# A change to a kernel

A Trainium2 kernel in raw Bass. Each change is traced through the code before it is run; then its result is given, and at the end why.

## The inputs

From the reference program:

~~~python
kernel_name = 'mk_seq_postln_d1_jaxref_r8_17b564'
~~~

The reference program's inputs, by name, type and shape:

~~~text
L0_attn_x: float32 [16, 512, 128]
L0_attn_Wz: float32 [128, 256]
L0_attn_Win: float32 [128, 648]
L0_attn_Wzg: float32 [256, 512]
L0_attn_Wout: float32 [512, 128]
L0_attn_dt_bias: float32 [8]
L0_attn_A_log: float32 [8]
L0_attn_D_param: float32 [8]
L0_ffn_P_w: float32 [64, 128]
L0_ffn_U1: float32 [12, 64]
L0_ffn_U2: float32 [12, 64]
L0_ffn_U3: float32 [12, 64]
L0_ffn_W1: float32 [12, 512, 128]
L0_ffn_W2: float32 [12, 128, 512]
L0_ffn_b2: float32 [12, 128]
~~~

## The kernel

This version passes the check below. Parts that the changes do not touch are left out, as marked.

~~~python
from contextlib import ExitStack
import numpy as np
import concourse.bass as bass
from concourse import mybir
F32 = mybir.dt.float32
F32R = mybir.dt.float32r
I32 = mybir.dt.int32
U32 = mybir.dt.uint32
ALU = mybir.AluOpType
ACT = mybir.ActivationFunctionType
AX = mybir.AxisListType
P = 128
D = 128
NB, T = 16, 512
NC = T // P
H, HD, NS = 8, 64, 64
NQ = H // 2
DI = H * HD
DZ = 2 * D
NK = DZ // P
E, TOPK = 12, 3
HID = 512
NH = HID // P
NG = E * D // T
EG = E // NG
# ... lines 26 to 32 stand in the diff
TT = GB * NC
WP = 2 * HID
ROUND = 1.5 * 2.0 ** 23
def tiles_of(g):
    return -(-((TOPK * GROUPS[g] * T + E * (P - 1)) // P) // 4) * 4
TG = max(tiles_of(g) for g in range(GR))
QUADS = [tiles_of(g) // 4 for g in range(GR)]
TILE0 = [sum(tiles_of(k) for k in range(g)) for g in range(GR + 1)]
XGL, HST, HBL, XPS, IDX, DWN, XQ = 2, 2, 2, 2, 3, 6, 2
# ... lines 42 to 62 left out
        self.before = [sum(counts[:u]) for u in range(len(counts) + 1)]
# ... lines 64 to 68 left out
def layer_program(nc, x, Wz, Win, Wzg, Wout, dt_bias, A_log, D_param, P_w, U1T, U2T, U3T, W1T, W2T, b2, out):
    ctx = ExitStack()
    with ctx:
        at = {}
        def sb(name, shape, dt=F32):
            at[name] = nc.sbuf_base
            return ctx.enter_context(nc.sbuf_tensor(name, shape, dt))
        def over(name, shape, dt, offset):
            return nc.alloc_sbuf_tensor_at(name, shape, dt, offset=offset)
# ... lines 78 to 84 left out
        wzg_hi, wzg_lo = sb("wzg_hi", [P, NK, DI], F32R), sb("wzg_lo", [P, NK, DI], F32R)
        wbdt = sb("wbdt", [P, NS + H])
        wout = sb("wout", [P, NQ, D])
        router = sb("router", [P, NR * E])
        b2_sb = sb("b2_sb", [E, D])
        ident4, upper = sb("ident4", [P, T]), sb("upper", [P, P])
        ident = ident4[:, 0:P]
# ... lines 92 to 96 left out
        x_in = sb("x_in", [P, NC, D])
# ... lines 98 to 102 left out
        Xd = sb("Xd", [P, NC, DI])
        Wt = sb("Wt", [P, 2, 2 * T])
        S, St = sb("S", [P, NC - 1, NQ * HD]), sb("St", [P, NQ * HD])
        ctd = sb("ctd", [P, 2, T - P])
        yt = sb("yt", [P, T])
        zg = sb("zg", [P, NQ, T])
        rates, BT = zg[:, NQ - 1, :], zg[0:NS, NQ - 2, :]
        pw, ut = zg[0:P_w.shape[0], 0, 0:D], zg[0:P_w.shape[0], 0, D:2 * D]
# ... lines 111 to 115 left out
        silu = Wt[:, 0, :].rearrange("p (k t) -> p k t", k=NK)
        pairs_f = Wt[:, 1, 0:DI]
# ... lines 118 to 146 stand in the diff
        rk, ixs = sb("rk", [P, TOPK, TT]), sb("ixs", [P, TOPK, TT], U32)
        wgt, pos_s = sb("wgt", [P, TOPK, TT]), sb("pos_s", [P, TOPK, TT])
# ... lines 149 to 151 left out
        tab_f, tab = sb("tab_f", [1, TG]), sb("tab", [1, 2, TG], I32)
        arena = sb("arena", [P, 8 * T])
        ring = arena[:, 0:4 * T].rearrange("p (r t) -> p r t", r=4)
        zeros = arena[:, 6 * T:8 * T]
        xgl = [arena[:, i * T:(i + 1) * T].rearrange("p (j d) -> p j d", j=4) for i in range(XGL)]
        hst = [arena[:, (2 + i) * T:(3 + i) * T] for i in range(HST)]
        hbl = [arena[:, (4 + i) * T:(5 + i) * T] for i in range(HBL)]
        acc = [arena[:, (6 + i) * T:(7 + i) * T].rearrange("p (c d) -> p c d", c=NC) for i in range(2)]
        acc_odd = sb("acc_odd", [P, D])
# ... lines 161 to 167 stand in the diff
        turn_bank = ctx.enter_context(nc.psum_tensor("turn_bank", [P, T], F32))
# ... lines 169 to 171 left out
        rb = ctx.enter_context(nc.psum_tensor("row_bank", [P, T], F32))
        prods = {}
        def product(name, n, step=1):
            prods[name] = Product(ctx.enter_context(nc.semaphore(name)), name, [n] * NB, step)
        def group_product(name, counts, step=1):
            prods[name] = Product(ctx.enter_context(nc.semaphore(name)), name, counts, step)
        for name, n in dict(
# ... lines 179 to 185 left out
            gelu=NC, ps_tg=NC, g_hi=NC, g_lo=NC, ps_y=NC * NG, comb=NC * (E + 1), ln2_v=7, ln2_s=2, o=1,
# ... lines 187 to 192 stand in the diff
            run_v=[n - 1 for n in GROUPS], ps_cnt=[1] * GR, pos_v=[12] * GR, pos=[1] * GR, tab_v=[3] * GR, tab=[1] * GR,
            scaled=[n * NC * TOPK for n in GROUPS], ps_tx=pairs_in, x_hi=pairs_in, x_lo=pairs_in, ps_h=tiles, h_out=tiles,
        ).items():
            group_product(name, counts)
        sems = {n: ctx.enter_context(nc.semaphore("set_" + n)) for n in
                ("mix_w", "win", "wbdt", "small", "decay_par", "ring0", "ring1", "ring2", "ring3",
                 "w_hi", "w_lo0", "w_lo1", "masks", "cast", "chain", "chain_d", "alog", "ps_r", "router", "pad", "zero_set", "zeroed",
                 "xgl0", "xgl1", "hst0", "hst1", "hbl0", "hbl1", "xps0", "xps1", "accl0", "accl1", "ost0", "ost1", "xst0")}
        waited = {}
        def wait(eng, name, b, k=None):
            p = prods[name]
            v = p.value(b, k)
            seen = waited.setdefault(id(eng), {})
            if v <= 0 or seen.get(name, 0) >= v:
                return
            seen[name] = v
            eng.wait_ge(p.sem, v)
        def landed(eng, name, n, size, each=1):
            if n < 0:
                return
            slot = f"{name}{n % size}"
            v = 16 * each * (n // size + 1)
            seen = waited.setdefault(id(eng), {})
            if seen.get(slot, 0) >= v:
                return
            seen[slot] = v
            eng.wait_ge(sems[slot], v)
        def alone(eng):
            eng.nop(nofuse=True)
        def sig(name, ins):
            p = prods[name]
            p.done += 1
            ins.then_inc(p.sem, p.step)
# ... lines 226 to 229 left out
        def mm3(ps, pairs, start=True, stop=True, before=lambda j: None):
            last = None
            n = len(pairs)
            for j, (s_hi, s_lo, m_hi, m_lo) in enumerate(pairs):
                before(j)
                nc.tensor.matmul(ps, s_hi, m_hi, start=start and j == 0, stop=False)
                nc.tensor.matmul(ps, s_hi, m_lo, start=False, stop=False)
                last = nc.tensor.matmul(ps, s_lo, m_hi, start=False, stop=stop and j == n - 1)
            return last
# ... lines 239 to 247 left out
        def bank_of(use):
            return xb[MIX_USE[use] % NX]
        tok = lambda c: slice(c * P, (c + 1) * P)
        PE, DVE, AC, PO, SP = nc.tensor, nc.vector, nc.scalar, nc.gpsimd, nc.sync
        NW = 2 * E
        CASTS = 9 + NC
        RING = 4
# ... lines 255 to 257 left out
        def w_tile(k):
            if k < E:
                return W1T[:, k, :], w1v[:, k, 0, :], w1v[:, k, 1, :], ring[:, k % RING, :]
# ... lines 261 to 266 stand in the diff
                SP.dma_start(st_win, Win[:, :]).then_inc(sems["win"], 16)
                SP.dma_start(st_wz, Wz[:, :]).then_inc(sems["mix_w"], 16)
                SP.dma_start(st_wzg, Wzg.rearrange("(k p) n -> p k n", p=P)).then_inc(sems["mix_w"], 16)
# ... lines 270 to 288 stand in the diff
                for m, v in ((ident4[:, :], 0.0), (upper[:, :], 1.0), (strict, 1.0)):
# ... lines 290 to 293 left out
                PO.memset(ctd[:, 0, 0:P], 0.0).then_inc(sems["masks"], 1)
# ... lines 295 to 319 left out
                DVE.wait_ge(sems["pad"], 1)
# ... lines 321 to 335 left out
                        DVE.tensor_tensor(lo, src, hi.bitcast(F32), ALU.subtract).then_inc(sems["cast"], 1)
# ... lines 337 to 343 left out
                DVE.tensor_tensor(wxd_lo[:, :], st_x, wxd_hi[:, :].bitcast(F32), ALU.subtract).then_inc(sems["cast"], 1)
                DVE.wait_ge(sems["masks"], 18)
                DVE.tensor_copy(strict_r[:, :], strict).then_inc(sems["cast"], 1)
                DVE.tensor_copy(pick[:, :], pick_f[:, :]).then_inc(sems["cast"], 1)
                DVE.tensor_copy(pairs[:, :], pairs_f).then_inc(sems["cast"], 1)
                DVE.tensor_copy(iota_e[:, :], iota_i[:, :]).then_inc(sems["cast"], 1)
                for c in range(NC):
                    DVE.tensor_copy(rows_s[:, tok(c)], ctd[:, 0, 0:P]).then_inc(sems["cast"], 1)
                DVE.wait_ge(sems["cast"], CASTS)
# ... lines 353 to 361 left out
        def router_product(eng):
            if eng is PE:
                PE.wait_ge(sems["small"], 16 * 6)
                PE.wait_ge(sems["pad"], 2)
                PE.matmul(rb[:, 0:NR * E], pw, ut[:, 0:NR * E], start=True, stop=True).then_inc(sems["ps_r"], 1)
            if eng is DVE:
                DVE.wait_ge(sems["ps_r"], 1)
                DVE.tensor_copy(router[:, :], rb[:, 0:NR * E]).then_inc(sems["router"], 1)
        def split_expert_weights(eng, ks):
            for k in ks:
                _, hi, lo, landing = w_tile(k)
# ... lines 373 to 388 stand in the diff
                ps = mix_bank(b, "xT")
# ... lines 390 to 392 left out
            if eng is AC:
                wait(AC, "ps_xT", b)
                wait(AC, "ps_yq", b - 1)
# ... lines 396 to 453 left out
        def mix_bc(eng, b):
# ... lines 455 to 458 left out
            if eng is AC:
                wait(AC, "ps_BC", b)
                wait(AC, "ps_G", b - 1)
                wait(AC, "ctd", b - 1)
# ... lines 463 to 465 left out
                sig("BC", AC.copy(CT[NS:2 * NS, :], bank_of("BC")[NS:2 * NS, :]))
# ... lines 467 to 473 stand in the diff
        def mix_z(eng, b):
            for k in range(NK):
# ... lines 476 to 480 left out
                if eng is AC:
                    wait(AC, "ps_z", b, k + 1)
                    wait(AC, "ps_yq", b - 1)
# ... lines 484 to 486 left out
                    sig("silu", DVE.scalar_tensor_tensor(silu[:, k, :], silu[:, k, :], 1.0, bank_of(f"z{k}")[:, :],
                                                         ALU.add, ALU.mult))
        def mix_silu_split(eng, b):
            for k in range(NK):
                if eng is AC:
                    wait(AC, "silu", b, k + 1)
                    wait(AC, "ps_yq", b - 1)
                    wait(AC, "state", b - 1)
# ... lines 495 to 503 stand in the diff
                if eng is PE:
                    ps = mix_bank(b, f"X{c}")
                    sig("ps_X", mm3(ps[:, :], [(xT_hi[:, tok(c)], xT_lo[:, tok(c)], wx_hi[:, :], wx_lo[:, :])]))
                if eng is DVE:
# ... lines 508 to 515 stand in the diff
                        delta[:, c, :].unsqueeze(2).to_broadcast([P, H, HD]), ALU.mult))
        def mix_zg(eng, b):
            for q in range(NQ):
                if eng is PE:
# ... lines 520 to 534 stand in the diff
        def inner(rows, sl):
            return rows[sl, :].rearrange("p (c t) -> p c t", c=NC)[:, :, 1:P]
        def mix_rates(eng, b):
# ... lines 538 to 579 left out
        def mix_scores(eng, b):
# ... lines 581 to 598 left out
# ... lines 599 to 609 stand in the diff
                        Xde[:, c, :].rearrange("p (h n) -> p h n", h=H), Xd[:, c, :].rearrange("p (h n) -> p h n", h=H),
                        ends[:, c * H:(c + 1) * H].unsqueeze(2).to_broadcast([P, H, HD]), ALU.mult))
        def mix_states(eng, b):
            N = NQ * HD
# ... lines 614 to 658 left out
        def mix_from_start(eng, b, q):
# ... lines 660 to 665 left out
# ... lines 666 to 672 stand in the diff
# ... lines 673 to 693 left out
            if eng is DVE:
                wait(DVE, "ps_yq", b, q + 1)
                wait(DVE, "zg", b, q + 1)
                sig("gated", DVE.tensor_tensor(zg[:, q, :], bank_of(f"y{q}")[:, :], zg[:, q, :], ALU.mult))
        def mix_out(eng, b):
            if eng is PE:
                wait(PE, "gated", b)
                ps = mix_bank(b, "out")
                for c in range(NC):
                    for q in range(NQ):
                        last = PE.matmul(ps[:, tok(c)], zg[:, q, tok(c)], wout[:, q, :], start=(q == 0), stop=(q == NQ - 1))
# ... lines 705 to 712 stand in the diff
# ... lines 713 to 744 left out
        def place(b):
            g = max(k for k in range(GR) if FIRST[k] <= b)
            return g, b - FIRST[g]
# ... lines 748 to 756 stand in the diff
                wait(PE, "x1", b)
                wait(PE, "xb", b - 1)
# ... lines 759 to 769 stand in the diff
            if eng is PE:
                wait(PE, "x1T", b)
                for c in range(NC):
                    last = PE.matmul(rb[:, c * P:c * P + NR * E], x1T[:, tok(c)], router[:, :], start=True, stop=True)
# ... lines 774 to 780 stand in the diff
# ... lines 781 to 784 left out
            if eng is DVE:
# ... lines 786 to 819 left out
                DVE.tensor_tensor(dw2[:, b % DWN, :, :], dw_k[:, 0, 0], dw_k[:, 2, 0], ALU.add)
                wait(DVE, "ps_dwT", b - 1)
                sig("dwr", DVE.tensor_tensor(dwpad[:, :, 0:E], dw_k[:, 0, 1], dw_k[:, 2, 1], ALU.add))
                wait(DVE, "scaled", g - 1, TOPK * NC * (s + 1))
                wait(DVE, "pos", g - 1)
                DVE.tensor_copy(wgt[:, :, mine], wv[:, :, :, 0])
                sig("wgt", DVE.tensor_copy(ixs[:, :, mine], ix[:, :, :].rearrange("p (c r) j -> p j c r", c=NC)[:, 0:TOPK, :, 0]))
# ... lines 827 to 853 left out
                sig("rk", DVE.tensor_reduce(rk[:, :, s * NC:(s + 1) * NC], rk_e[:, :, :, :], AX.X, ALU.add))
# ... lines 855 to 863 left out
        def route_rows(eng, b):
            if eng is PE:
                wait(PE, "dwr", b)
                wait(PE, "rk", b)
                alone(PE)
                for c in range(NC):
                    last = PE.transpose(rb[0:DWROW, tok(c)], dwpad[:, c, :], ident[:, :])
                sig("ps_dwT", last)
            if eng is AC:
                wait(AC, "ps_dwT", b)
                sig("dwT", AC.copy(dwT[:, :], rb[0:DWROW, :]))
        def route_b2(eng, b):
# ... lines 876 to 881 left out
# ... lines 882 to 888 stand in the diff
        def positions(eng, g):
            b = FIRST[g + 1] - 1
            nt = GROUPS[g] * NC
            if eng is PE:
                wait(PE, "run", b)
                wait(PE, "xb", b)
# ... lines 895 to 922 left out
                sig("pos", DVE.tensor_tensor(idx[:, g % IDX, :, 0:nt], pos_s[:, :, 0:nt], rk[:, :, 0:nt], ALU.add))
# ... lines 924 to 929 left out
                sig("tab", DVE.tensor_scalar(tab[:, g % 2, :], tab_f[:, :], float(WP), None, ALU.mult))
        def gathered(eng, g):
            if g >= 0:
                for n in range(FIRST[g + 1] * NC - HBL, FIRST[g + 1] * NC):
# ... lines 934 to 946 stand in the diff
        def scale_x(eng, g, t):
            s = FIRST[g] * NC + t
            if eng is AC:
                if t == 0:
                    wait(AC, "x1", FIRST[g + 1] - 1)
# ... lines 952 to 958 stand in the diff
                if t == 0:
# ... lines 960 to 971 stand in the diff
            if eng is SP:
                if q == 0:
                    for s in range(FIRST[g + 1] * NC - XPS, FIRST[g + 1] * NC):
                        landed(SP, "xps", s, XPS, TOPK)
# ... lines 976 to 982 stand in the diff
                landed(PE, "xgl", n // 2, XGL)
                wait(PE, "x_lo", 0, n - 1)
                for j in range(2):
                    last = PE.transpose(tp[n % 2][:, tok(j)], xgl[n // 2 % XGL][:, 2 * (n % 2) + j, :], ident[:, :])
                sig("ps_tx", last)
        def split_slots(eng, g, p):
            n = 2 * sum(QUADS[:g]) + p
            hi, lo = xq_hi[:, n % XQ, :], xq_lo[:, n % XQ, :]
            if eng is AC:
# ... lines 992 to 994 left out
                else:
                    wait(AC, "ps_h", g - 1, 4 * QUADS[g - 1] + 2 * (p - XQ) + 2 if g else None)
# ... lines 997 to 1000 left out
        def expert_in(eng, g, j):
            n = 2 * sum(QUADS[:g]) + j // 2
# ... lines 1003 to 1008 stand in the diff
# ... lines 1009 to 1012 left out
        def evict_in(eng, g, j):
# ... lines 1014 to 1019 stand in the diff
            v = TILE0[g] + j
            if eng is SP:
                if j == 0:
                    gathered(SP, g - 2)
                wait(SP, "h_out", g, j + 1)
                SP.dma_start(hs[g % 2][j * P:(j + 1) * P, :], hst[v % HST]).then_inc(sems[f"hst{v % HST}"], 16)
        def gather_h(eng, g, t, k):
            n = FIRST[g] * NC + t
            if eng is PO:
# ... lines 1029 to 1031 left out
                if k == 0:
                    if n >= HBL:
# ... lines 1034 to 1040 stand in the diff
            if eng is AC:
                landed(AC, "hbl", n, HBL, TOPK)
                sig("gelu", AC.activation(hbl[n % HBL], hbl[n % HBL], ACT.Gelu))
# ... lines 1044 to 1046 left out
        def turn_hidden(eng, g, t):
            n = FIRST[g] * NC + t
            if eng is PE:
                wait(PE, "gelu", n // NC, n % NC + 1)
                combined(PE, n - 1, 1)
                for k in range(NH):
                    last = PE.transpose(yb[0][:, tok(k)], hbl[n % HBL][:, tok(k)], ident[:, :])
                sig("ps_tg", last)
        def split_hidden(eng, g, t):
            n = FIRST[g] * NC + t
            b, c = divmod(n, NC)
            if eng is AC:
                wait(AC, "ps_tg", b, c + 1)
                if n:
                    wait(AC, "ps_y", (n - 1) // NC, ((n - 1) % NC + 1) * NG)
                sig("g_hi", AC.copy(gt_hi[:, :], yb[0][:, :]))
            if eng is DVE:
                wait(DVE, "g_hi", b, c + 1)
                sig("g_lo", DVE.tensor_tensor(gt_lo[:, :], yb[0][:, :], gt_hi[:, :].bitcast(F32), ALU.subtract))
        def load_acc(eng, b):
            if eng is SP:
                if b == 0:
                    zeroed(SP)
                landed(SP, "ost", b - 2, 2)
                landed(SP, "xst", b, 1)
                SP.dma_start(acc[b % 2], xbs[b].rearrange("(c p) d -> p c d", p=P)).then_inc(sems[f"accl{b % 2}"], 16)
        def expert_out(eng, g, i):
            t, m = divmod(i, NG)
            n = FIRST[g] * NC + t
            b, c = divmod(n, NC)
# ... lines 1077 to 1082 stand in the diff
                                                        for k in range(NH)]))
        def combine(eng, g, i):
# ... lines 1085 to 1108 left out
        def finish_root(eng, b):
            if eng is AC:
                norm_stats(AC, b, "ln2", acc[b % 2])
        def finish(eng, b):
            norm_apply(eng, b, "ln2", acc[b % 2], acc[b % 2], "o", lambda: None)
            if eng is SP:
# ... lines 1115 to 1239 stand in the diff
            mix_X(eng, b, range(NC))
            router_product(eng)
# ... lines 1242 to 1284 stand in the diff
        block = ctx.enter_context(nc.Block())
# ... lines 1286 to 1311 left out
        U1T=lay(np.asarray(L0_ffn_U1).T), U2T=lay(np.asarray(L0_ffn_U2).T), U3T=lay(np.asarray(L0_ffn_U3).T),
        W1T=lay(np.asarray(L0_ffn_W1).transpose(2, 0, 1)),
        W2T=lay(w2.transpose(2, 0, 1).reshape(w2.shape[2], -1)),
        b2=lay(L0_ffn_b2),
# ... lines 1316 to 1322 left out
~~~

## The check

Each version is built for the chip and then run in the instruction-level simulator with its race detector on. The run must end, and the outputs must be finite and agree with the reference within bounds. A version can fail by a data race, a semaphore race, a deadlock, NaN or inf, wrong values, a read of memory that it has not written, or a refusal by the build. The simulator fills memory that was never written with NaN and refuses most reads of bytes that still belong to an earlier tile.

## Change 1, to the kernel above

~~~diff
--- before.py
+++ after.py
@@ -26,7 +26,7 @@
 NR = 3
 DTROW = 64
 DWROW = 32
-GROUPS = (2, 2, 2, 2, 2, 2, 2, 2)
+GROUPS = (1, 2, 2, 2, 2, 2, 2, 2, 1)
 GR = len(GROUPS)
 FIRST = tuple(sum(GROUPS[:g]) for g in range(GR + 1))
 GB = max(GROUPS)
@@ -118,29 +118,29 @@
         strict = Wt[:, 0, 0:P]
         Xde = Wt[:, :, :].rearrange("p a b -> p (a b)")[:, 0:(NC - 1) * DI].rearrange("p (c n) -> p c n", c=NC - 1)
         silu_hi = over("silu_hi", [P, NK, T], F32R, at["S"])
-        silu_lo = [over("silu_lo0", [P, T], F32R, at["ctd"])[:, :], over("silu_lo1", [P, T], F32R, at["yt"])[:, :]]
+        silu_lo = over("silu_lo", [P, NK, T], F32R, at["Wt"])
         x1g = sb("x1g", [P, GB, NC, D])
         x1T = yt[:, :]
         dwT = yt[0:DWROW, :]
-        flat_k = zg[:, 0, 0:TOPK * 2 * NC * E]
+        route_w = Wt[:, 1, :]
+        n_dw, n_mx, n_hot, n_rank = TOPK * 2 * NC * E, NC * NR * 8, TOPK * NC * NR * E, TOPK * NC * E
+        flat_k = route_w[:, 0:n_dw]
         dw_k = flat_k.rearrange("p (k r c e) -> p k r c e", k=TOPK, r=2, c=NC)
         lg = flat_k[:, 0:NC * NR * E].rearrange("p (g e) -> p g e", e=E)
         m01 = flat_k[:, 0:NC * E].rearrange("p (c e) -> p c e", e=E)
-        mx = zg[:, 0, TOPK * 2 * NC * E:TOPK * 2 * NC * E + NC * NR * 8].rearrange("p (g j) -> p g j", j=8)
+        mx = route_w[:, n_dw:n_dw + n_mx].rearrange("p (g j) -> p g j", j=8)
         ix = sb("ix", [P, NC * NR, 8], U32)
-        route_w = Wt[:, 1, :]
-        n_hot = TOPK * NC * NR * E
-        n_rank = TOPK * NC * E
-        hot = zg[:, 1, 0:n_hot].rearrange("p (k g e) -> p k g e", k=TOPK, e=E)
-        rk_e = route_w[:, n_hot:n_hot + n_rank].rearrange("p (k c e) -> p k c e", k=TOPK, c=NC)
-        pos_e = route_w[:, n_hot + n_rank:n_hot + n_rank + TOPK * TT * E].rearrange("p (k t e) -> p k t e", k=TOPK, t=TT)
-        tab_e = route_w[0:1, 0:TG * E].rearrange("p (j e) -> p j e", e=E)
+        route_c = ctd[:, :, :].rearrange("p a b -> p (a b)")
+        hot = route_c[:, 0:n_hot].rearrange("p (k g e) -> p k g e", k=TOPK, e=E)
+        rk_e = route_c[:, n_hot:n_hot + n_rank].rearrange("p (k c e) -> p k c e", k=TOPK, c=NC)
+        pos_e = route_c[:, 0:TOPK * TT * E].rearrange("p (k t e) -> p k t e", k=TOPK, t=TT)
+        tab_e = route_c[0:1, TOPK * TT * E:TOPK * TT * E + TG * E].rearrange("p (j e) -> p j e", e=E)
         em, wall = sb("em", [P, NC * NR, TOPK]), sb("wall", [P, TOPK, NC * NR])
         ssum, srec = sb("ssum", [P, NC * NR]), sb("srec", [P, NC * NR])
         dwpad = sb("dwpad", [P, NC, DWROW])
         dw2 = sb("dw2", [P, DWN, NC, E])
         M, run, run_new = sb("M", [P, NC, E]), sb("run", [P, E]), sb("run_new", [P, E])
-        xbuf = Xd[:, NC - 1, :].rearrange("p (c d) -> p c d", c=NC)
+        xbuf = yt[:, :].rearrange("p (c d) -> p c d", c=NC)
         st6, mv, nrm = sb("st6", [P, NC, 6]), sb("mv", [P, NC, 2]), sb("nrm", [P, 6, NC])
         st6o, mvo, nrmo = sb("st6o", [P, NC, 6]), sb("mvo", [P, NC, 2]), sb("nrmo", [P, 6, NC])
         norm_of = {"ln1": (st6, mv, nrm), "ln2": (st6o, mvo, nrmo)}
@@ -161,7 +161,7 @@
         xps = sb("xps", [P, XPS, TOPK, D])
         xq_hi, xq_lo = sb("xq_hi", [P, XQ, 2 * P], F32R), sb("xq_lo", [P, XQ, 2 * P], F32R)
         gt_hi, gt_lo = sb("gt_hi", [P, T], F32R), sb("gt_lo", [P, T], F32R)
-        xs = nc.dram_tensor("xs", (TG * P, D), F32, kind="Internal").ap()
+        xs = [nc.dram_tensor(f"xs{i}", (TG * P, D), F32, kind="Internal").ap() for i in range(2)]
         hs = [nc.dram_tensor(f"hs{i}", (TG * P, HID), F32, kind="Internal").ap() for i in range(2)]
         xbs = nc.dram_tensor("xbs", (NB, T, D), F32, kind="Internal").ap()
         xb = [ctx.enter_context(nc.psum_tensor(f"mix_bank{n}", [P, T], F32)) for n in range(NX)]
@@ -187,6 +187,7 @@
         ).items():
             product(name, n)
         product("x_in", 1, 16)
+        product("xr", 1, 16)
         pairs_in = [2 * sum(QUADS)]
         tiles = [tiles_of(g) for g in range(GR)]
         for name, counts in dict(
@@ -261,6 +262,12 @@
             kc, g = divmod(k - E, NG)
             cols = slice(g * T, (g + 1) * T)
             return W2T[kc * P:(kc + 1) * P, cols], w2_hi[:, kc, cols], w2_lo[:, kc, cols], ring[:, k % RING, :]
+        def load_expert_weights(k):
+            if k >= RING:
+                SP.wait_ge(sems["w_hi"], k - RING + 1)
+                SP.wait_ge(sems[f"w_lo{k % 2}"], (k - RING) // 2 + 1)
+                SP.wait_ge(sems[f"ring{k % RING}"], 16 * (k // RING))
+            SP.dma_start(ring[:, k % RING, :], w_tile(k)[0]).then_inc(sems[f"ring{k % RING}"], 16)
         def setup(eng):
             if eng is SP:
                 SP.dma_start(x_in[:, :, :], x[0].rearrange("(c p) d -> p c d", p=P)).then_inc(prods["x_in"].sem, 16)
@@ -270,19 +277,14 @@
                 SP.dma_start(bias_b[:, :], dt_bias.partition_broadcast(P)).then_inc(sems["decay_par"], 16)
                 SP.dma_start(neg_a[:, :], A_log.partition_broadcast(P)).then_inc(sems["decay_par"], 16)
                 SP.dma_start(d_b[:, :], D_param.partition_broadcast(P)).then_inc(sems["decay_par"], 16)
-                for k in range(NW):
-                    if k == RING:
-                        SP.dma_start(wout[:, :, :], Wout.rearrange("(q p) n -> p q n", p=P)).then_inc(sems["small"], 16)
-                        SP.dma_start(pw, P_w[:, :]).then_inc(sems["small"], 16)
-                        SP.wait_ge(sems["pad"], 2)
-                        for r, u in enumerate((U1T, U2T, U3T)):
-                            SP.dma_start(ut[:, r * E:(r + 1) * E], u[:, :]).then_inc(sems["small"], 16)
-                        SP.dma_start(b2_sb[:, :], b2[:, :]).then_inc(sems["small"], 16)
-                    if k >= RING:
-                        SP.wait_ge(sems["w_hi"], k - RING + 1)
-                        SP.wait_ge(sems[f"w_lo{k % 2}"], (k - RING) // 2 + 1)
-                        SP.wait_ge(sems[f"ring{k % RING}"], 16 * (k // RING))
-                    SP.dma_start(ring[:, k % RING, :], w_tile(k)[0]).then_inc(sems[f"ring{k % RING}"], 16)
+                SP.dma_start(wout[:, :, :], Wout.rearrange("(q p) n -> p q n", p=P)).then_inc(sems["small"], 16)
+                SP.dma_start(pw, P_w[:, :]).then_inc(sems["small"], 16)
+                SP.wait_ge(sems["pad"], 2)
+                for r, u in enumerate((U1T, U2T, U3T)):
+                    SP.dma_start(ut[:, r * E:(r + 1) * E], u[:, :]).then_inc(sems["small"], 16)
+                SP.dma_start(b2_sb[:, :], b2[:, :]).then_inc(sems["small"], 16)
+                for k in range(RING):
+                    load_expert_weights(k)
             if eng is PO:
                 PO.memset(wbdt[:, :], 0.0).then_inc(sems["pad"], 1)
                 PO.memset(ut, 0.0).then_inc(sems["pad"], 1)
@@ -373,16 +375,15 @@
                 if eng is AC:
                     AC.wait_ge(sems[f"ring{k % RING}"], 16 * (k // RING + 1))
                     AC.copy(hi, landing).then_inc(sems["w_hi"], 1)
+                if eng is SP and k + RING < NW:
+                    load_expert_weights(k + RING)
                 if eng is (PO, DVE)[k % 2]:
                     eng.wait_ge(sems["w_hi"], k + 1)
                     eng.tensor_tensor(lo, landing, hi.bitcast(F32), ALU.subtract).then_inc(sems[f"w_lo{k % 2}"], 1)
-        def expert_weights_ready(eng):
-            if eng in (PE, DVE, AC, SP, PO):
-                eng.wait_ge(sems["w_lo0"], NW // 2)
-                eng.wait_ge(sems["w_lo1"], NW // 2)
-                eng.wait_ge(sems["w_hi"], NW)
-            if eng is PE:
-                eng.wait_ge(sems["router"], 1)
+        def expert_weights_ready(eng, n):
+            eng.wait_ge(sems["w_lo0"], n // 2)
+            eng.wait_ge(sems["w_lo1"], n // 2)
+            eng.wait_ge(sems["w_hi"], n)
         def mix_x(eng, b):
             if eng is PE:
                 wait(PE, "x_in", b)
@@ -467,7 +468,6 @@
         def mix_load_next(eng, b):
             if eng is SP:
                 wait(SP, "ps_xT", b)
-                wait(SP, "x1", b)
                 sig("x_in", SP.dma_start(x_in[:, :, :], x_rows(b + 1)))
         def x_rows(b):
             return x[b].rearrange("(c p) d -> p c d", p=P)
@@ -495,9 +495,7 @@
                     sig("silu_hi", AC.copy(silu_hi[:, k, :], silu[:, k, :]))
                 if eng is PO:
                     wait(PO, "silu_hi", b, k + 1)
-                    wait(PO, "ps_b2", b - 1)
-                    wait(PO, "ps_yq", b - 1)
-                    sig("silu_lo", PO.tensor_tensor(silu_lo[k], silu[:, k, :], silu_hi[:, k, :].bitcast(F32),
+                    sig("silu_lo", PO.tensor_tensor(silu_lo[:, k, :], silu[:, k, :], silu_hi[:, k, :].bitcast(F32),
                                                     ALU.subtract))
         def mix_X(eng, b, cs):
             for c in cs:
@@ -508,8 +506,6 @@
                     wait(DVE, "ps_X", b, c + 1)
                     wait(DVE, "ps_yq", b - 1)
                     wait(DVE, "a_split", b)
-                    if c == NC - 1:
-                        landed(DVE, "xst", b - 1, 1)
                     sig("Xd", DVE.tensor_tensor(
                         Xd[:, c, :].rearrange("p (h n) -> p h n", h=H),
                         bank_of(f"X{c}")[:, :].rearrange("p (h n) -> p h n", h=H),
@@ -520,15 +516,13 @@
                     wait(PE, "silu_lo", b)
                     ps = mix_bank(b, f"zg{q}")
                     w = slice(q * P, (q + 1) * P)
-                    sig("ps_zg", mm3(ps[:, :], [(wzg_hi[:, k, w], wzg_lo[:, k, w], silu_hi[:, k, :], silu_lo[k])
+                    sig("ps_zg", mm3(ps[:, :], [(wzg_hi[:, k, w], wzg_lo[:, k, w], silu_hi[:, k, :], silu_lo[:, k, :])
                                                 for k in range(NK)]))
                 if eng is AC:
                     wait(AC, "ps_zg", b, q + 1)
                     wait(AC, "ps_out", b - 1)
                     wait(AC, "ps_G", b)
                     wait(AC, "cum_lo", b)
-                    wait(AC, "rk", b - 1)
-                    wait(AC, "wgt", b - 1)
                     sig("zg", AC.copy(zg[:, q, :], bank_of(f"zg{q}")[:, :]))
         RATES, RATES_LO = slice(0, H), slice(LOROW, LOROW + H)
         CUM, CUM_LO = slice(DTROW, DTROW + H), slice(DTROW + LOROW, DTROW + LOROW + H)
@@ -599,11 +593,8 @@
             if eng is PO:
                 for c in range(NC - 1):
                     wait(PO, "ends", b)
-                    wait(PO, "rk", b - 1)
                     wait(PO, "wgt", b - 1)
-                    if b and place(b)[1] == 0:
-                        wait(PO, "pos", place(b)[0] - 1)
-                        wait(PO, "tab", place(b)[0] - 1)
+                    wait(PO, "ps_zg", b)
                     wait(PO, "Xd", b, c + 1)
                     wait(PO, "silu_lo", b)
                     sig("Xde", PO.tensor_tensor(
@@ -666,7 +657,10 @@
             if eng is DVE:
                 wait(DVE, "ps_decb", b, q + 1)
                 wait(DVE, "BC", b)
-                wait(DVE, "ps_zg", b)
+                wait(DVE, "rk", b - 1)
+                if b and place(b)[1] == 0:
+                    wait(DVE, "pos", place(b)[0] - 1)
+                    wait(DVE, "tab", place(b)[0] - 1)
                 wait(DVE, "ps_yq", b if q >= 2 else b - 1, q - 1 if q >= 2 else None)
                 sig("ctd", DVE.tensor_tensor(ctd[:, q % 2, :], bank_of(f"decb{q}")[:, 0:cols], CT[:, P:T], ALU.mult))
         def mix_y(eng, b, q):
@@ -705,8 +699,16 @@
                 sig("ps_out", last)
             if eng is DVE:
                 wait(DVE, "ps_out", b)
-                sig("v", DVE.tensor_tensor(x_in[:, :, :], bank_of("out")[:, :].rearrange("p (c d) -> p c d", c=NC),
-                                           x_in[:, :, :], ALU.add))
+                wait(DVE, "xr", b)
+                sig("v", DVE.tensor_tensor(x1g[:, b % GB, :, :], bank_of("out")[:, :].rearrange("p (c d) -> p c d", c=NC),
+                                           x1g[:, b % GB, :, :], ALU.add))
+        def mix_residual(eng, b):
+            if eng is SP:
+                if b >= GB:
+                    wait(SP, "xb", b - GB)
+                    g, s = place(b - GB)
+                    wait(SP, "scaled", g, TOPK * NC * (s + 1))
+                sig("xr", SP.dma_start(x1g[:, b % GB, :, :], x_rows(b)))
         def norm_stats(eng, b, pre, src):
             st6, mv, nrm = norm_of[pre]
             veps, lnv, r0 = (nrm[:, k, :] for k in range(3))
@@ -748,9 +750,8 @@
         def route_norm(eng, b):
             if eng is DVE:
                 wait(DVE, "v", b)
-            norm_stats(eng, b, "ln1", x_in)
-            g, s = place(b)
-            norm_apply(eng, b, "ln1", x_in, x1g[:, s, :, :], "x1", lambda: wait(DVE, "scaled", g - 1, TOPK * NC * (s + 1)))
+            norm_stats(eng, b, "ln1", x1g[:, b % GB, :, :])
+            norm_apply(eng, b, "ln1", x1g[:, b % GB, :, :], x1g[:, b % GB, :, :], "x1", lambda: None)
         def route_transpose(eng, b):
             g, s = place(b)
             if eng is PE:
@@ -759,11 +760,11 @@
                 if s == 0:
                     wait(PE, "pos_v", g - 1, 1)
                 for c in range(NC):
-                    last = PE.transpose(rb[:, tok(c)], x1g[:, s, c, :], ident[:, :])
+                    last = PE.transpose(rb[:, tok(c)], x1g[:, b % GB, c, :], ident[:, :])
                 sig("ps_x1T", last)
             if eng is AC:
                 wait(AC, "ps_x1T", b)
-                wait(AC, "ps_zg", b)
+                landed(AC, "xst", b - 1, 1)
                 sig("x1T", AC.copy(x1T, rb[:, :]))
         def route_logits(eng, b):
             g, s = place(b)
@@ -774,7 +775,7 @@
                 sig("ps_lg", last)
             if eng is AC:
                 wait(AC, "ps_lg", b)
-                wait(AC, "dwr", b - 1)
+                wait(AC, "ps_yq", b)
                 sig("lg", AC.copy(lg[:, :, :].rearrange("p (c r) e -> p c (r e)", c=NC),
                                   rb[:, :].rearrange("p (c n) -> p c n", c=NC)[:, :, 0:NR * E]))
         def route_weights(eng, b):
@@ -882,7 +883,7 @@
             if eng is DVE:
                 wait(DVE, "ps_b2", b)
                 landed(DVE, "xst", b - 1, 1)
-                sig("xb", DVE.tensor_tensor(xbuf[:, :, :], rb[:, :].rearrange("p (c d) -> p c d", c=NC), x1g[:, s, :, :], ALU.add))
+                sig("xb", DVE.tensor_tensor(xbuf[:, :, :], rb[:, :].rearrange("p (c d) -> p c d", c=NC), x1g[:, b % GB, :, :], ALU.add))
             if eng is SP:
                 wait(SP, "xb", b)
                 SP.dma_start(xbs[b].rearrange("(c p) d -> p c d", p=P), xbuf[:, :, :]).then_inc(sems["xst0"], 16)
@@ -934,13 +935,14 @@
                     landed(eng, "hbl", n, HBL, TOPK)
         def slot_of(g, k, t):
             return bass.IndirectOffsetOnAxis(ap=idx[:, g % IDX, k, t:t + 1], axis=0)
-        CLEARS = -(-TG // 8)
+        CLEARS = 2 * -(-TG // 8)
         def clear_slots(eng, n):
             if eng is SP:
                 if n == 0:
                     SP.wait_ge(sems["zero_set"], 1)
-                r0, r1 = n * 8 * P, min((n + 1) * 8 * P, TG * P)
-                SP.dma_start(xs[r0:r1, :].rearrange("(j p) d -> p j d", p=P),
+                to, r0 = xs[n % 2], n // 2 * 8 * P
+                r1 = min(r0 + 8 * P, TG * P)
+                SP.dma_start(to[r0:r1, :].rearrange("(j p) d -> p j d", p=P),
                              zeros[:, 0:r1 - r0].rearrange("p (j d) -> p j d", d=D)).then_inc(sems["zeroed"], 16)
         def zeroed(eng):
             eng.wait_ge(sems["zeroed"], 16 * CLEARS)
@@ -952,7 +954,7 @@
                     wait(AC, "wgt", FIRST[g + 1] - 1)
                 landed(AC, "xps", s - XPS, XPS, TOPK)
                 for k in range(TOPK):
-                    sig("scaled", AC.activation(xps[:, s % XPS, k, :], x1g[:, t // NC, t % NC, :], ACT.Copy, scale=wgt[:, k, t:t + 1]))
+                    sig("scaled", AC.activation(xps[:, s % XPS, k, :], x1g[:, (FIRST[g] + t // NC) % GB, t % NC, :], ACT.Copy, scale=wgt[:, k, t:t + 1]))
         def scatter_x(eng, g, t):
             s = FIRST[g] * NC + t
             if eng is PO:
@@ -960,12 +962,12 @@
                     wait(PO, "pos", g)
                     if g == 0:
                         zeroed(PO)
-                    else:
-                        for q in range(QUADS[g - 1] - XGL, QUADS[g - 1]):
-                            landed(PO, "xgl", sum(QUADS[:g - 1]) + q, XGL)
+                    if g >= 2:
+                        for q in range(QUADS[g - 2] - XGL, QUADS[g - 2]):
+                            landed(PO, "xgl", sum(QUADS[:g - 2]) + q, XGL)
                 wait(PO, "scaled", g, TOPK * (t + 1))
                 for k in range(TOPK):
-                    PO.indirect_dma_start(out=xs[:, :], out_offset=slot_of(g, k, t), in_=xps[:, s % XPS, k, :],
+                    PO.indirect_dma_start(out=xs[g % 2][0:tiles_of(g) * P, :], out_offset=slot_of(g, k, t), in_=xps[:, s % XPS, k, :],
                                           in_offset=None).then_inc(sems[f"xps{s % XPS}"], 16)
         def load_slots(eng, g, q):
             n = sum(QUADS[:g]) + q
@@ -976,7 +978,9 @@
                 if n >= XGL:
                     landed(SP, "xgl", n - XGL, XGL)
                     wait(SP, "ps_tx", 0, 2 * (n - XGL + 1))
-                SP.dma_start(xgl[n % XGL], xs[q * T:(q + 1) * T, :].rearrange("(j p) d -> p j d", p=P)).then_inc(sems[f"xgl{n % XGL}"], 16)
+                if n == 0:
+                    expert_weights_ready(SP, NW)
+                SP.dma_start(xgl[n % XGL], xs[g % 2][q * T:(q + 1) * T, :].rearrange("(j p) d -> p j d", p=P)).then_inc(sems[f"xgl{n % XGL}"], 16)
         def turn_slots(eng, g, p):
             n = 2 * sum(QUADS[:g]) + p
             if eng is PE:
@@ -1003,6 +1007,8 @@
             if eng is PE:
                 if j == 0:
                     wait(PE, "tab", g)
+                    if g == 0:
+                        expert_weights_ready(PE, E)
                 at = PE.value_load(tab[0:1, g % 2, j:j + 1], min_val=0, max_val=(E - 1) * WP)
                 wait(PE, "x_lo", 0, n + 1)
                 wait(PE, "h_out", g - 1 if j == 0 else g, None if j == 0 else j)
@@ -1014,6 +1020,8 @@
             v = TILE0[g] + j
             if eng is AC:
                 wait(AC, "ps_h", g, j + 1)
+                if v == 0:
+                    expert_weights_ready(AC, NW)
                 landed(AC, "hst", v - HST, HST)
                 sig("h_out", AC.copy(hst[v % HST], hbank[:, :]))
         def store_in(eng, g, j):
@@ -1034,7 +1042,7 @@
                         wait(PO, "ps_tg", (n - HBL) // NC, (n - HBL) % NC + 1)
                 else:
                     PO.wait_ge(sems[f"hbl{n % HBL}"], 16 * (TOPK * (n // HBL) + k))
-                PO.indirect_dma_start(out=hbl[n % HBL], out_offset=None, in_=hs[g % 2][:, :], in_offset=slot_of(g, k, t),
+                PO.indirect_dma_start(out=hbl[n % HBL], out_offset=None, in_=hs[g % 2][0:tiles_of(g) * P, :], in_offset=slot_of(g, k, t),
                                       compute_op=ALU.add if k else ALU.bypass).then_inc(sems[f"hbl{n % HBL}"], 16)
         def expert_gelu(eng, g, t):
             n = FIRST[g] * NC + t
@@ -1077,6 +1085,8 @@
             w = slice(m * T, (m + 1) * T)
             if eng is PE:
                 wait(PE, "g_lo", b, c + 1)
+                if n == 0 and m == 0:
+                    expert_weights_ready(PE, NW)
                 if m != 1:
                     combined(PE, *((n - 1, 2) if m == 0 else (n, 0)))
                 sig("ps_y", mm3(yb[(m + 1) % 2][:, :], [(gt_hi[:, tok(k)], gt_lo[:, tok(k)], w2_hi[:, k, w], w2_lo[:, k, w])
@@ -1115,125 +1125,170 @@
                 wait(SP, "o", b)
                 SP.dma_start(out[b].rearrange("(c p) d -> p c d", p=P), acc[b % 2]).then_inc(sems[f"ost{b % 2}"], 16)
         HOOKS = 21
-        XS, LS = 10, 13
-        YS, AHEAD = 18, 12
-        def due(at, span, n):
-            return range(max(0, n * at // span), max(0, min(n, n * (at + 1) // span))) if at < span else range(0)
-        def share(eng, b, i):
-            now = b * HOOKS + i
+        END = NB * HOOKS
+        SCATTERS, FILL = 0.8, 6
+        def plan():
+            at_hook = {}
+            def put(now, what, *args):
+                at_hook.setdefault(now, {}).setdefault(what, []).append(args)
+            tile_hook, job_hook, turn_hook = 0, 0.0, []
             for g in range(GR):
-                at, span, nt = now - FIRST[g + 1] * HOOKS, HOOKS * GROUPS[g], GROUPS[g] * NC
-                dy = at - span - YS
-                d2 = dy + AHEAD
-                jobs = nt * NG
-                if at < 0 or dy > span + 8:
-                    continue
-                j, tiles_in = at - LS, 4 * QUADS[g]
-                if j == -2:
-                    for q in range(XGL):
-                        load_slots(eng, g, q)
-                if j == -1:
-                    turn_slots(eng, g, 0)
-                    split_slots(eng, g, 0)
-                if 0 <= j < tiles_in:
-                    expert_in(eng, g, j)
-                    evict_in(eng, g, j)
-                    p, r = divmod(j, 2)
-                    if r == 0 and p + 1 < 2 * QUADS[g]:
-                        turn_slots(eng, g, p + 1)
-                        split_slots(eng, g, p + 1)
-                        if p % 2 == 0 and p // 2 + XGL < QUADS[g]:
-                            load_slots(eng, g, p // 2 + XGL)
-                    store_in(eng, g, j)
-                for k in reversed(range(TOPK)):
-                    for t in due(d2 - k, span, nt):
-                        if t % NC == 0 and k == 0:
-                            load_acc(eng, FIRST[g] + t // NC)
-                        gather_h(eng, g, t, k)
-                for t in due(d2 - 4, span, nt):
-                    expert_gelu(eng, g, t)
-                for i in due(dy - 4, span, jobs):
-                    if i % (NC * NG) == NC * NG - 1:
-                        finish(eng, FIRST[g] + i // (NC * NG))
-                for i in due(dy - 2, span, jobs):
-                    if i % (NC * NG) == NC * NG - 1:
-                        finish_root(eng, FIRST[g] + i // (NC * NG))
-                if dy == -1 and g == 0:
-                    turn_hidden(eng, 0, 0)
-                    split_hidden(eng, 0, 0)
-                for i in due(dy, span, jobs):
-                    expert_out(eng, g, i)
-                    combine(eng, g, i)
-                    if i % NG == NG - 1 and (i < jobs - 1 or g + 1 < GR):
-                        after = (g, i // NG + 1) if i < jobs - 1 else (g + 1, 0)
-                        turn_hidden(eng, *after)
-                        split_hidden(eng, *after)
-                for t in due(at - 1, XS, nt):
-                    scatter_x(eng, g, t)
-                for t in due(at, XS, nt):
-                    scale_x(eng, g, t)
-            if HOOKS <= now < HOOKS + CLEARS:
-                clear_slots(eng, now - HOOKS)
-        TAIL = 2 * HOOKS * GROUPS[-1] + YS + 8
+                ended, nt = FIRST[g + 1] * HOOKS - 1, GROUPS[g] * NC
+                for t in range(nt):
+                    now = ended + 1 + int(t / SCATTERS)
+                    put(now, "scale", g, t)
+                    put(now + 1, "scatter", g, t)
+                tile_hook = max(tile_hook, now + 3)
+                put(tile_hook - 2, "first_load", g)
+                put(tile_hook - 1, "first_turn", g)
+                for j in range(4 * QUADS[g]):
+                    put(tile_hook, "tile", g, j)
+                    tile_hook += 1
+                ready = tile_hook - 1 + FILL
+                for t in range(nt):
+                    b, c = FIRST[g] + t // NC, t % NC
+                    turn = max(turn_hook[-1][1] if turn_hook else 0, ready)
+                    turn_at = max(turn, ready)
+                    for k in range(TOPK):
+                        put(turn_at - 5 + k, "gather", g, t, k)
+                    if c == 0:
+                        put(turn_at - 5, "acc", b)
+                    put(turn_at - 1, "gelu", g, t)
+                    put(turn_at, "turn", g, t)
+                    job_hook = max(job_hook, turn_at + 1.0)
+                    for m in range(NG):
+                        put(int(job_hook), "job", g, t * NG + m)
+                        last = int(job_hook)
+                        job_hook += HOOKS / (NC * NG) if job_hook < END else 1.0
+                    turn_hook.append((n_of(g, t), last))
+                    if c == NC - 1:
+                        put(last + 2, "root", b)
+                        put(last + 4, "finish", b)
+            for k in range(NW):
+                put(k // 2, "weights", k)
+            for n in range(CLEARS):
+                put(8 + n, "clear", n)
+            return at_hook
+        def n_of(g, t):
+            return FIRST[g] * NC + t
+        PLAN = plan()
+        LAST = max(PLAN)
+        def share(eng, now):
+            todo = PLAN.get(now, {})
+            for g, in todo.get("first_load", ()):
+                for q in range(XGL):
+                    load_slots(eng, g, q)
+            for g, in todo.get("first_turn", ()):
+                turn_slots(eng, g, 0)
+                split_slots(eng, g, 0)
+            for g, j in todo.get("tile", ()):
+                expert_in(eng, g, j)
+                evict_in(eng, g, j)
+                p, r = divmod(j, 2)
+                if r == 0 and p + 1 < 2 * QUADS[g]:
+                    turn_slots(eng, g, p + 1)
+                    split_slots(eng, g, p + 1)
+                    if p % 2 == 0 and p // 2 + XGL < QUADS[g]:
+                        load_slots(eng, g, p // 2 + XGL)
+                store_in(eng, g, j)
+            for b, in todo.get("acc", ()):
+                load_acc(eng, b)
+            for g, t in todo.get("gelu", ()):
+                expert_gelu(eng, g, t)
+            for b, in todo.get("finish", ()):
+                finish(eng, b)
+            for b, in todo.get("root", ()):
+                finish_root(eng, b)
+            for g, i in todo.get("job", ()):
+                expert_out(eng, g, i)
+                combine(eng, g, i)
+            for g, t in todo.get("turn", ()):
+                turn_hidden(eng, g, t)
+                split_hidden(eng, g, t)
+            for g, t, k in todo.get("gather", ()):
+                gather_h(eng, g, t, k)
+            for g, t in todo.get("scatter", ()):
+                scatter_x(eng, g, t)
+            for g, t in todo.get("scale", ()):
+                scale_x(eng, g, t)
+            for k, in todo.get("weights", ()):
+                split_expert_weights(eng, [k])
+            for n, in todo.get("clear", ()):
+                clear_slots(eng, n)
+        def front_x(eng, b):
+            mix_x(eng, b)
+            if b + 1 < NB:
+                mix_load_next(eng, b)
         def body(eng, b):
             more = b + 1 < NB
-            mix_silu_split(eng, b)
-            mix_X(eng, b, range(1, NC))
-            share(eng, b, 0)
-            mix_rates(eng, b)
-            mix_zg(eng, b)
-            share(eng, b, 1)
-            mix_scores(eng, b)
-            share(eng, b, 2)
-            mix_states(eng, b)
-            mix_decay(eng, b, 0)
-            share(eng, b, 3)
+            hook = [b * HOOKS]
+            def tick():
+                share(eng, hook[0])
+                hook[0] += 1
             for q in range(NQ):
                 mix_from_start(eng, b, q)
                 mix_decay(eng, b, 2 * q + 1)
-                share(eng, b, 4 + 2 * q)
+                tick()
                 if q < NQ - 1:
                     mix_decay(eng, b, 2 * q + 2)
                 mix_y(eng, b, q)
-                share(eng, b, 5 + 2 * q)
+                tick()
+            mix_residual(eng, b)
+            if more:
+                front_x(eng, b + 1)
+            tick()
             mix_out(eng, b)
-            share(eng, b, 12)
-            route_norm(eng, b)
-            share(eng, b, 13)
-            if more:
-                mix_load_next(eng, b)
-            route_transpose(eng, b)
-            share(eng, b, 14)
-            route_logits(eng, b)
-            if more:
-                mix_x(eng, b + 1)
-            share(eng, b, 15)
-            route_weights(eng, b)
             if more:
                 mix_dt(eng, b + 1)
                 mix_bc(eng, b + 1)
-            share(eng, b, 16)
-            route_rank(eng, b)
-            share(eng, b, 17)
+            tick()
+            route_norm(eng, b)
             if more:
                 mix_z(eng, b + 1)
+            tick()
+            if more:
+                mix_silu_split(eng, b + 1)
+            tick()
+            route_transpose(eng, b)
+            if more:
+                mix_X(eng, b + 1, [0, 1])
+            tick()
+            route_logits(eng, b)
+            if more:
+                mix_X(eng, b + 1, [2, 3])
+            tick()
+            if more:
+                mix_rates(eng, b + 1)
+            tick()
+            route_weights(eng, b)
+            if more:
+                mix_zg(eng, b + 1)
+            tick()
+            route_rank(eng, b)
+            tick()
+            if more:
+                mix_scores(eng, b + 1)
             route_rows(eng, b)
-            share(eng, b, 18)
+            tick()
             route_b2(eng, b)
-            share(eng, b, 19)
+            tick()
             if more:
-                mix_X(eng, b + 1, [0])
+                mix_states(eng, b + 1)
             if place(b)[1] == GROUPS[place(b)[0]] - 1:
                 positions(eng, place(b)[0])
-            share(eng, b, 20)
-        def first_body(eng, b):
-            mix_x(eng, b)
+            tick()
+            if more:
+                mix_decay(eng, b + 1, 0)
+            tick()
+            assert hook[0] == (b + 1) * HOOKS
+        def first_front(eng, b):
+            front_x(eng, b)
             neg_a_ready(eng)
             if eng is PE:
                 PE.wait_ge(sems["wbdt"], 2)
             mix_dt(eng, b)
             if eng is PE:
-                PE.wait_ge(sems["cast"], 7 + NC)
+                PE.wait_ge(sems["cast"], CASTS)
             mix_bc(eng, b)
             mix_z(eng, b)
             mix_silu_split(eng, b)
@@ -1242,43 +1297,16 @@
             mix_rates(eng, b)
             mix_zg(eng, b)
             mix_scores(eng, b)
-            split_expert_weights(eng, range(0, 4))
             mix_states(eng, b)
             mix_decay(eng, b, 0)
-            k = 4
-            for q in range(NQ):
-                mix_from_start(eng, b, q)
-                mix_decay(eng, b, 2 * q + 1)
-                split_expert_weights(eng, range(k, k + 2))
-                if q < NQ - 1:
-                    mix_decay(eng, b, 2 * q + 2)
-                mix_y(eng, b, q)
-                split_expert_weights(eng, range(k + 2, k + 4))
-                k += 4
-            split_expert_weights(eng, range(k, NW))
-            mix_out(eng, b)
-            expert_weights_ready(eng)
-            route_norm(eng, b)
-            mix_load_next(eng, b)
-            route_transpose(eng, b)
-            route_logits(eng, b)
-            mix_x(eng, b + 1)
-            route_weights(eng, b)
-            mix_dt(eng, b + 1)
-            mix_bc(eng, b + 1)
-            route_rank(eng, b)
-            mix_z(eng, b + 1)
-            route_rows(eng, b)
-            route_b2(eng, b)
-            mix_X(eng, b + 1, [0])
         def program(eng):
             waited[id(eng)] = {}
             setup(eng)
-            first_body(eng, 0)
-            for b in range(1, NB):
+            first_front(eng, 0)
+            for b in range(NB):
                 body(eng, b)
-            for now in range(NB * HOOKS, NB * HOOKS + TAIL):
-                share(eng, now // HOOKS, now % HOOKS)
+            for now in range(END, LAST + 1):
+                share(eng, now)
             if eng is SP:
                 for b in range(NB - 2, NB):
                     landed(SP, "ost", b, 2)
~~~

### Trace

1. The hunks in order.
- GROUPS goes from eight 2s to (1,2,2,2,2,2,2,2,1); GR = 9, GB = 2, FIRST = 0,1,3,5,7,9,11,13,15,16.
- Overlays: silu_lo moves to Wt[:,0,:]; flat_k and mx to Wt[:,1,:]; hot, rk_e, pos_e and tab_e to ctd; xbuf to yt.
- xs becomes two DRAM tensors; a product xr is added.
- Expert weight loads leave setup; expert_weights_ready takes a count and moves to first uses; the router wait goes.
- x_in loses its x1 wait. The residual is loaded into x1g[b % GB] and updated in place.
- Waits on rk, wgt, ps_zg, dwr and xst are moved or dropped.
- CLEARS doubles, scatter waits on g-2, and the indirect DMAs get sliced DRAM operands.
- share becomes a plan by hook, and body is reordered so that xT of b+1 precedes out of b.

2. Overlay sizes. route_w needs n_dw = 3·2·4·12 = 288 and n_mx = 96, so 384 of 1024. In ctd (768 floats), hot is 432 and rk_e 144, ending at 576; pos_e is 0:288 and tab_e ends at 288 + 36·12 = 720. silu_lo is 1024 floats, exactly silu. All fit.

3. silu_lo in place: PO waits `silu_hi` and then subtracts over the same elements. Can Xde overwrite it before PE reads it? Xde now has `wait(PO, "ps_zg", b)`. Closed.

4. lg in Wt[:,1,:]: AC waits `ps_yq` b, so the Wt readers of batch b are finished. The previous dw_k reads precede `wgt` b-1, which Xde(b) waited for before ps_yq(b) could come. After lg(b), Xde(b+1) waits `wgt` b. Whether m01 is read later in route_rank stands in lines left out. hot and rk_e are protected at the next ctd write by `wait(DVE, "rk", b - 1)`, and pos_e and tab_e by pos and tab.

5. BT lies in zg row NQ-2, and mix_bc(b+1) now comes after mix_out(b) in the same hook, behind mix_dt(b+1). Could AC write BT while PE reads zg for out? AC waits `ps_BC` b+1, a PE matmul issued after out(b). The Trainium skill's TensorE page states that matmuls start and complete in program order. Closed.

6. yt holds x1T, dwT and xbuf. The x1T write now has `landed(AC, "xst", b - 1, 1)`, and xb waits ps_b2(b) before overwriting dwT. Any mix-phase writer of yt is not printed.

7. x1g slots: the load for b waits xb(b-2) and the scaled count of that batch. For b = 3, place(1) = (1,0) and the wait is 12 into group 1; scale t = 3 of that group stands at hook 63+3 = 66, while residual(3) is behind hook 70. For b = 4, place(2) = (1,1) and the wait is 24 of group 1's 24. Both are satisfiable. Two xr DMAs are not in flight together, since SP waits xb(b) in route_b2 before residual(b+1).

8. The removed router wait: DVE copies router before it issues v(0). VectorE is strict FIFO, and PE's transpose waits x1(0), which follows v(0). The read is ordered.

9. Weights: hooks 0 to 11 split k = 0..23. SP loads k+4 after w_hi k+1 and the matching w_lo. PE waits 6, 6, 12 before W1 and 12, 12, 24 before W2; SP waits for all before xgl takes the ring, and AC before hst. Closed.

10. Slots and tiles: tiles_of is 24 for one batch (23 full tiles rounded up) and 36 for two. Clears are 10 DMAs at hooks 8..17, covering 4608 rows in each xs. Scatter g waits the last two xgl loads of g-2. Indices stay below 24·128 for the small groups.

11. Plan by hand. g0: scales 21..24, tiles 27..50, first turn 56. g1: scales 63..71, tiles 74..109, turns from 115. g2: tiles 116..151, turns from 157. g8: tiles 362..385, turns from 391. In the tail, turns are 3 hooks apart, so gather(n) at turn-5 follows turn(n-2) at turn-6. finish(b-2) at last+4 precedes load_acc(b) at about last+7. No cycle here.

12. Bank order: xT(b+1) is now issued before out(b). If both use one mix bank, xT would wait on an eviction issued later. MIX_USE and mix_bank are left out, so this stays open.

13. Group counts with unequal neighbours. route_weights keeps `wait(DVE, "scaled", g - 1, TOPK * NC * (s + 1))`. The product is `scaled=[n * NC * TOPK for n in GROUPS]` = 12, 24, ..., 24, 12, with `before` as prefix sums: 0, 12, 36 and on. Batch 0: g = 0, so g-1 is negative and there is no wait. Batch 1: g = 1, s = 0, wait for 12 in group 0, reached at hook 24; DVE's route_weights(1) is at hook 37. Batch 2: g = 1, s = 1, wait for 3·4·2 = 24 in group 0, which signals only 12. Does that matter? By prefix plus k, the value is 0 + 24 = 24.

14. Who brings scaled from 12 to 24? Only scale_x of group 1, t = 0..3. At t = 0 AC runs `wait(AC, "wgt", FIRST[g + 1] - 1)`, which is wgt(2). wgt(2) is signalled by DVE's ixs copy, directly after the wait of step 13. So DVE waits for 24 while AC cannot pass 12 until DVE signals. In program order, DVE's wait is at body 2, around hook 58, and the scales at hook 63. The cycle is closed on every schedule.

15. Could the wait be skipped? `wait` returns only if v <= 0 or the value was already seen; DVE has seen 12. The body of Product.value is left out. Only a clamp of k to the group's count would turn 24 into 12. With equal groups of 2, no scaled wait at this line exceeded its count, so the old kernel never depended on a clamp here. Other groups are harmless: for g = 2..7 the previous group has 24, and for g = 8 only s = 0 occurs, asking 12.

16. Weighing. The overlays, the residual, the weights and the plan close on printed lines, save the hidden yt, m01 and bank order. The strongest finding is the scaled wait for batch 2: it asks for 24 from a group of 12 and meets AC's wait on wgt(2). It holds whatever the timing, unless the unprinted value function clamps; the bank-order question would also end in a hang. The forecast is a deadlock in body 2, DVE and AC waiting on each other.

Verdict before the run: it deadlocks (chance of passing: 36 in 100).

### Result

The version deadlocked.

~~~text
DeadlockException: Deadlock detected!
simulate(): machine quiescent with 10 timeline(s) still parked — deadlock:
  Core 0: DVE waits for ACT, ACT waits for PE, PE waits for DVE.
  Core 0: DVE is stuck at I-16134 (TensorCopy, kernel.py:826): scaled (Sem182) is 12 and must be >= 24. ACT I-21781 (Activation, kernel.py:957) would add 1, but comes 6 instructions after I-21772, where ACT is stuck; 179 more instructions would add to it.
  Core 0: ACT is stuck at I-21772 (TensorCopy, kernel.py:875): ps_dwT (Sem161) is 2 and must be >= 3. PE I-2644 (Matmult, kernel.py:871) would add 1, but comes 4 instructions after I-2640, where PE is stuck; 13 more instructions would add to it.
  Core 0: PE is stuck at I-2640 (EventSemaphore, just before kernel.py:871): rk (Sem159) is 2 and must be >= 3. DVE I-16149 (TensorReduce, kernel.py:855) would add 1, but comes 10 instructions after I-16134, where DVE is stuck; 13 more instructions would add to it.
  Core 0: SP is stuck at I-250 (DMACopy, kernel.py:889): xb (Sem164) is 2 and must be >= 3. DVE I-16165 (TensorTensor, kernel.py:886) would add 1, but comes 20 instructions after I-16134, where DVE is stuck; 13 more instructions would add to it.
  Core 0: PL i
~~~

## Trying a fix

Steps 13 and 14 found it. The message's DVE at kernel.py:826, scaled 12 against 24, is the batch 2 wait on group 0. ACT's I-21781 needs batch 2 first; its stop on ps_dwT, and PE's on rk, close the loop. The message is cut at PL. Capping the count by the previous group's size cures it.

~~~diff
--- before.py
+++ after.py
@@ -822,5 +822,5 @@
                 wait(DVE, "ps_dwT", b - 1)
                 sig("dwr", DVE.tensor_tensor(dwpad[:, :, 0:E], dw_k[:, 0, 1], dw_k[:, 2, 1], ALU.add))
-                wait(DVE, "scaled", g - 1, TOPK * NC * (s + 1))
+                wait(DVE, "scaled", g - 1, TOPK * NC * min(s + 1, GROUPS[g - 1]))
                 wait(DVE, "pos", g - 1)
                 DVE.tensor_copy(wgt[:, :, mine], wv[:, :, :, 0])
~~~

Batch 2 then asks for 12, already reached. Its wgt columns have no reader in group 0, so nothing is left unguarded; later groups keep their counts, and group 8 asks for 12 of 24. The residual wait uses a batch's own group and cannot exceed its count. The risk is a fault hidden so far: slot reuse between groups, the final group of one, or an overlay guarded in left-out lines. The planned hooks leave room, so passing is likelier than not. Chance of passing: 72 in 100.

The patched version passed the check.

The run confirms the capped count: the hang is gone and no other fault showed; the patched version was not run on a chip. The patch cures the fault. For batch 2 it asks for 12, group 0's whole count, and every other batch keeps its old count, so no overlap and no part of the change is given up. No other printed wait asks for more than the group it names supplies.

## Why change 1 failed

The deciding rule comes from the code and the message: a wait must not need increments that lie behind itself. Before the change every group had two batches, so the previous group always supplied the count asked for. A chip would hang too (not run); the Trainium skill's hang page lists unsatisfiable semaphore waits as a cause.

The trace in hindsight. The forecast of a deadlock was right, and steps 13 and 14 decided it.

Step 1 is false in "Expert weight loads leave setup": `setup` still issues the first four, in `for k in range(RING):`, and only the later ones leave it. Step 13 is false in "DVE's route_weights(1) is at hook 37": counting `tick()` calls, it lies between hooks 35 and 36. Step 14 is false in "around hook 58": batch 2's call lies between 56 and 57. Step 16 is false in "DVE and AC waiting on each other": the ring runs through PE. AC parks at batch 2's `ps_dwT` wait, before the `wgt` wait that step 14 names.

The result settles step 15's doubt: the unprinted `value` does not clamp. The patched version settles the open bank order of step 12 and the unprinted uses in steps 4 and 6 for the simulator only.

To carry over. When equal groups become unequal, recompute every wait that indexes the previous group by the current group's position, and compare it with what that previous group signals, at each size boundary.
